# A change to a kernel

A Trainium2 kernel in raw Bass. Each change is traced through the code before it is run; then its result is given, and at the end why.

## The inputs

The reference program's inputs, by name, type and shape:

~~~text
x: float32 [3125, 160]
src: int32 [53125]
dst: int32 [53125]
edge_attr_16: float32 [53125, 16]
edge_attr_3: float32 [53125, 3]
edge_attr_4: float32 [53125, 4]
edge_attr_64: float32 [53125, 64]
edge_attr_8: float32 [53125, 8]
node_vec1: float32 [3125, 1]
L0_gnn_W_skip0: float32 [64, 96]
L0_gnn_W_skip1: float32 [32, 32]
L0_gnn_W_nl0: float32 [64, 64]
L0_gnn_W_nl1: float32 [32, 32]
L0_gnn_W_fc1: float32 [64, 64]
L0_gnn_W_fc2: float32 [64, 224]
L0_gnn_W_out_s: float32 [96, 96]
L0_gnn_W_out_v: float32 [128, 32]
L1_gnn_W_sc_s: float32 [64, 64]
L1_gnn_W_sc_v: float32 [32, 32]
L1_gnn_W1_s: float32 [64, 64]
L1_gnn_W1_v: float32 [32, 32]
L1_gnn_W2_s: float32 [96, 64]
L1_gnn_W2_v: float32 [96, 32]
L1_gnn_W3: float32 [96, 1]
L1_gnn_fcW1: float32 [8, 64]
L1_gnn_fcW2: float32 [64, 192]
L2_gnn_gamma_s: float32 [64]
L2_gnn_beta_s: float32 [64]
L2_gnn_gamma_v: float32 [32]
L2_gnn_Ws_src: float32 [64, 64]
L2_gnn_Wv_src: float32 [32, 32]
L2_gnn_Ws_dst: float32 [64, 64]
L2_gnn_Wv_dst: float32 [32, 32]
L2_gnn_W_rbf: float32 [16, 224]
L2_gnn_W_alpha: float32 [96, 64]
L2_gnn_alpha_dot: float32 [1, 4, 16]
L2_gnn_Ws_val: float32 [96, 64]
L2_gnn_Wv_val: float32 [128, 32]
L2_gnn_Wg: float32 [64, 32]
L2_gnn_w2_ss: float32 [64]
L2_gnn_w2_sv: float32 [64]
L2_gnn_w2_vs: float32 [32]
L2_gnn_w2_vv0: float32 [32]
L2_gnn_w2_vv1: float32 [32]
L2_gnn_Ws_vlin: float32 [96, 64]
L2_gnn_Wv_vlin: float32 [128, 32]
L2_gnn_Wps: float32 [64, 64]
L2_gnn_Wpv: float32 [32, 32]
L3_gnn_Wfc1: float32 [16, 64]
L3_gnn_Wfc2: float32 [64, 192]
L3_gnn_Wsc0: float32 [64, 64]
L3_gnn_Wsc1: float32 [32, 32]
L3_gnn_Wl1_0: float32 [64, 64]
L3_gnn_Wl1_1: float32 [32, 32]
L3_gnn_Wl2_s: float32 [96, 64]
L3_gnn_Wl2_v: float32 [96, 32]
L3_gnn_Wa: float32 [96, 1]
~~~

## The kernel

This version passes the check below. Parts that the changes do not touch are left out, as marked.

~~~python
from contextlib import ExitStack, contextmanager
import numpy as np
import concourse.bass as bass
from concourse import mybir
F32 = mybir.dt.float32
BF16 = mybir.dt.bfloat16
I32 = mybir.dt.int32
ALU = mybir.AluOpType
ACT = mybir.ActivationFunctionType
AX = mybir.AxisListType
P = 128
N, E = 3125, 53125
CS, CV = 64, 32
D = CS + 3 * CV
NT = -(-N // P)
# ... lines 16 to 19 left out
OCT = 8
TURNS = CHUNKS // OCT
HI = NT + 1
G = 4
SLOT = P * G
SLOTS = (E + NT * (SLOT - 1)) // SLOT
# ... lines 26 to 28 left out
WS, WD = 2 + 3 + 64, 2 + 4 + 8 + 16
PAIRS = SLOTS // 2
# ... lines 31 to 35 left out
class Steps:
    def __init__(self, eng, sem, before=0, per_turn=0, turn=0):
        self.eng, self.sem, self.n, self.per_turn = eng, sem, 0, per_turn
        self.base = turn * per_turn + before
    def did(self, ins):
        ins.then_inc(self.sem, 1)
        self.n += 1
        return self.n
    def wait(self, n):
        self.eng.wait_ge(self.sem, self.base + n)
    def then(self, ins):
        self.wait(self.did(ins))
    def end(self):
        assert not self.per_turn or self.n == self.per_turn, (self.n, self.per_turn)
def settle(eng, passed):
    eng.sem_inc(passed, 1)
# ... lines 52 to 60 left out
def spread(ap, axis, count):
    a = ap.unsqueeze(axis)
    shape = list(a.shape)
    shape[axis] = count
    return a.broadcast_to(shape)
def prepare(nc, d, s):
    with signals(nc) as signal, ExitStack() as ctx:
        def sb(name, shape, dt=F32):
            return ctx.enter_context(nc.sbuf_tensor(name, shape, dt))
# ... lines 70 to 94 left out
                    sp.dma_start(view[a], fill[:, 0:per * w]).then_inc(sem["stored"], 16)
# ... lines 96 to 98 left out
                sp.dma_start(d.keyrow[k].rearrange("(r x) -> r x", x=512), krow[k][:, :]).then_inc(sem["stored"], 16)
                sp.dma_start(d.hirow[k].rearrange("(r x) -> r x", x=512), hrow[k][:, :]).then_inc(sem["stored"], 16)
                stores += 2
            sp.wait_ge(sem["stored"], 16 * stores)
# ... lines 103 to 143 left out
def count_nodes(nc, s):
    with signals(nc) as signal, ExitStack() as ctx:
        def sb(name, shape, dt=F32):
            return ctx.enter_context(nc.sbuf_tensor(name, shape, dt))
# ... lines 148 to 154 left out
        first = [sb(f"tile_first{k}", [HI, 1]) for k in range(2)]
# ... lines 156 to 163 left out
        last = [sb(f"last{k}", [P, SLOTS]) for k in range(2)]
# ... lines 165 to 169 left out
        turned = s.bank[5]
# ... lines 171 to 257 left out
def place_edges(nc, d, s):
    widths = (WS, WD)
    with signals(nc) as signal, ExitStack() as ctx:
        def sb(name, shape, dt=F32):
            return ctx.enter_context(nc.sbuf_tensor(name, shape, dt))
        krow = [sb(f"krow{k}", [P, OCT * P]) for k in range(2)]
        hrow = [sb(f"hrow{k}", [HI, OCT * P]) for k in range(2)]
        pay = [sb(f"place_pay{k}", [P, OCT, widths[k]]) for k in range(2)]
# ... lines 266 to 279 left out
        passed = signal("place_passed")
        count = [s.bank[0][0:HI, 0:P], s.bank[1][0:HI, 0:P]]
# ... lines 282 to 296 left out
                                 ).then_inc(sem["pay_in", k], 16)
# ... lines 298 to 308 left out
        def _(pe):
            for k in range(2):
                pe.matmul(count[k], s.ident[0:HI, 0:HI], s.start[k][:, :], start=True, stop=False,
                          skip_group_check=True).then_inc(sem["count_added", k], 1)
            with pe.Fori(0, TURNS) as t:
                for c in range(OCT):
                    for k in range(2):
# ... lines 316 to 323 left out
                        pe.matmul(count[k], hot_hi[k][:, c, :], hot_lo[k][:, c, :], start=False, stop=False,
                                  skip_group_check=True).then_inc(sem["count_added", k], 1)
# ... lines 326 to 357 left out
                    dve.wait_ge(sem["pay_in", k], (t + 1) * 16)
# ... lines 359 to 375 left out
def outer_steps(dve, st, out, xs, xv, y, y0, w, tmp, cross, fresh):
    per = 128 if cross else 96
    comp = [out[:, :, 96 + per * i:96 + per * (i + 1)] for i in range(3)]
    vec = out[:, :, 96:96 + 3 * per].rearrange("p g (i c) -> p g i c", i=3)
    spread_y = lambda lo, hi, n: spread(y[:, :, lo:hi], 3, n)
    dots = tmp.dots
    st.did(dve.tensor_tensor(dots, xv[:, :, 0:3], spread_y(0, 3, CV), ALU.mult))
    if cross:
        st.did(dve.tensor_tensor(tmp.left, xv[:, :, 1:4], spread_y(2, 5, CV), ALU.mult))
        st.did(dve.tensor_tensor(tmp.right, xv[:, :, 2:5], spread_y(1, 4, CV), ALU.mult))
    if y0 is not None:
        xs0 = tmp.xs0 if w is not None else out[:, :, 0:CS]
        xv0 = tmp.xv0 if w is not None else vec[:, :, :, CS:CS + CV]
        st.did(dve.tensor_tensor(xs0, xs, spread(y0, 2, CS), ALU.mult))
        a = st.did(dve.tensor_tensor(xv0, xv[:, :, 0:3], spread(spread(y0, 2, 3), 3, CV), ALU.mult))
    else:
        xs0, xv0 = xs, xv[:, :, 0:3]
    st.wait(st.n)
    st.did(dve.tensor_tensor(tmp.sum2, dots[:, :, 0], dots[:, :, 1], ALU.add))
    if cross:
        target = tmp.left if w is not None else vec[:, :, :, 96:128]
        st.did(dve.tensor_tensor(target, tmp.left, tmp.right, ALU.subtract))
    st.wait(st.n)
    st.did(dve.tensor_tensor(tmp.dot if w is not None else out[:, :, CS:CS + CV], tmp.sum2, dots[:, :, 2], ALU.add))
    if w is None:
        st.did(dve.tensor_tensor(vec[:, :, :, 0:CS], spread(xs, 2, 3), spread_y(0, 3, CS), ALU.mult))
        st.wait(st.n)
        return
    fresh()
    st.did(dve.tensor_tensor(tmp.ws, w[:, :, CS:2 * CS], xs, ALU.mult))
    st.did(dve.tensor_tensor(out[:, :, 0:CS], w[:, :, 0:CS], xs0, ALU.mult))
    st.did(dve.tensor_tensor(vec[:, :, :, CS:CS + CV], spread(w[:, :, 128:160], 2, 3), xv0, ALU.mult))
    if cross:
        st.did(dve.tensor_tensor(vec[:, :, :, 96:128], spread(w[:, :, 192:224], 2, 3), tmp.left, ALU.mult))
    st.wait(st.n)
    st.did(dve.tensor_tensor(out[:, :, CS:CS + CV], w[:, :, 160:192], tmp.dot, ALU.mult))
    st.did(dve.tensor_tensor(vec[:, :, :, 0:CS], spread(tmp.ws, 2, 3), spread_y(0, 3, CS), ALU.mult))
# ... lines 413 to 418 left out
def edge_layer(nc, s, name, k, rows, table, agg, attr, y_at, y0_at, unit, cross, w1, w2, silu_scale):
# ... lines 420 to 423 left out
    at, kk = attr
    with signals(nc) as signal, ExitStack() as ctx:
        def sb(n, shape, dt=F32):
            return ctx.enter_context(nc.sbuf_tensor(f"{name}_{n}", shape, dt))
        def sem2(n):
            return [signal(f"{name}_{n}{b}") for b in range(2)]
        pay = [sb(f"pay{b}", [P, G, w_row]) for b in range(2)]
        nodes = [sb(f"nodes{b}", [P, G, width]) for b in range(2)]
        index = [sb(f"index{b}", [P, G], I32) for b in range(2)]
        out_row = [sb(f"out_row{b}", [P, 1], I32) for b in range(2)]
        rel = [sb(f"rel{b}", [P, G]) for b in range(2)]
        y5 = [sb(f"y5{b}", [P, G, 5]) for b in range(2)]
        y0 = [sb(f"y0{b}", [P, G]) for b in range(2)]
# ... lines 437 to 444 left out
        at_in = sb("attr_t", [kk, SLOT])
# ... lines 446 to 448 left out
        pay_in, turned, at_copied, hid_made, bent_made, hid_copied, w_made = (sem2(n) for n in (
            "pay_in", "turned", "attr_copied", "hid_made", "bent_made", "hid_copied", "w_made"))
        index_steps, gathered, squared, rooted, product_steps, summed, acc_made, stored, row_copied = (
            sem2(n) for n in ("index_steps", "gathered", "squared", "rooted", "product_steps", "summed", "acc_made",
                              "stored", "row_copied"))
# ... lines 454 to 456 left out
        passed = signal(f"{name}_passed")
        w_ps = [s.pair[b][:, :].rearrange("p (g c) -> p g c", g=G) for b in range(2)]
        turn_ps, hid_ps = s.bank[4], s.bank[5]
# ... lines 460 to 499 left out
        def _(act):
            def front(b, t):
                if unit:
                    act.wait_ge(squared[b], t + 1)
                    act.activation(norm[b][:, :], norm2[b][:, :], ACT.Sqrt).then_inc(rooted[b], 1)
                act.wait_ge(turned[b], t + 1)
                act.activation(at_in[:, :], turn_ps[0:kk, :], ACT.Copy).then_inc(at_copied[b], 1)
                act.wait_ge(hid_made[b], t + 1)
                if silu_scale is None:
                    act.activation(hid[:, :], hid_ps[0:CS, :], ACT.Relu).then_inc(hid_copied[b], 1)
                else:
                    act.wait_ge(hid_copied[1 - b], t + b)
                    act.activation(bent[:, :], hid_ps[0:CS, :], ACT.Tanh, scale=silu_scale / 2).then_inc(bent_made[b], 1)
# ... lines 513 to 518 left out
        def _(pe):
            def front(b, t):
                pe.wait_ge(pay_in[b], 16 * (t + 1))
                pe.wait_ge(at_copied[1 - b], t + b)
                settle(pe, passed)
                for g in range(G):
                    mm = pe.transpose(turn_ps[0:kk, g * P:(g + 1) * P], pay[b][:, g, at:at + kk], s.ident[:, :])
                mm.then_inc(turned[b], 1)
                pe.wait_ge(at_copied[b], t + 1)
                pe.wait_ge(hid_copied[1 - b], t + b)
                settle(pe, passed)
                pe.matmul(hid_ps[0:CS, :], w1, at_in[:, :], start=True, stop=True).then_inc(hid_made[b], 1)
                pe.wait_ge(hid_copied[b], t + 1)
                pe.wait_ge(product_steps[b], PRODUCT_STEPS * t)
                for g in range(G):
                    mm = pe.matmul(w_ps[b][:, g, 0:nw], hid[:, g * P:(g + 1) * P], w2, start=True, stop=True,
                                   skip_group_check=True)
                mm.then_inc(w_made[b], 1)
            def back(b, t):
                pe.wait_ge(product_steps[b], PRODUCT_STEPS * (t + 1))
                pe.wait_ge(acc_made[b], t)
                for g in range(G):
                    mm = pe.matmul(sum_ps[b], hot[b][:, g, :], msg[b][:, g, :], start=(g == 0), stop=(g == G - 1))
                mm.then_inc(summed[b], 1)
# ... lines 543 to 552 left out
        def _(dve):
            def indices(b, t):
                cols = bass.ds(2 * t + b, 1)
                dve.wait_ge(pay_in[b], 16 * (t + 1))
                dve.wait_ge(gathered[b], 16 * G * t)
                dve.wait_ge(product_steps[b], PRODUCT_STEPS * t)
                st = Steps(dve, index_steps[b], 0, INDEX_STEPS, t)
                st.did(dve.tensor_scalar(index[b][:, :], pay[b][:, :, 1], float(N - 1), None, ALU.min))
                st.did(dve.tensor_scalar(rel[b][:, :], pay[b][:, :, 0], s.tile_key[k][:, cols], None, ALU.subtract))
                st.did(dve.tensor_copy(y5[b][:, :, 0:3], pay[b][:, :, y_at:y_at + 3]))
                st.did(dve.tensor_copy(y5[b][:, :, 3:5], pay[b][:, :, y_at:y_at + 2]))
                if y0_at is not None:
                    st.did(dve.tensor_copy(y0[b][:, :], pay[b][:, :, y0_at]))
                if unit:
                    st.did(dve.tensor_tensor(sq[b][:, :, :], pay[b][:, :, y_at:y_at + 3], pay[b][:, :, y_at:y_at + 3],
                                             ALU.mult))
                    st.wait(st.n)
                    dve.tensor_reduce(norm2[b][:, :], sq[b][:, :, :], AX.X, ALU.add).then_inc(squared[b], 1)
                st.end()
            def product(b, t):
                st = Steps(dve, product_steps[b], 0, PRODUCT_STEPS, t)
                dve.wait_ge(index_steps[b], INDEX_STEPS * (t + 1))
                dve.wait_ge(product_steps[1 - b], PRODUCT_STEPS * (t + b))
                dve.wait_ge(summed[b], t)
                st.did(dve.tensor_tensor(hot[b][:, :, :], spread(s.lane[:, :], 1, G), spread(rel[b][:, :], 2, P),
                                         ALU.is_equal))
                y = y5[b]
                if unit:
                    dve.wait_ge(rooted[b], t + 1)
                    st.then(dve.reciprocal(inv[:, :], norm[b][:, :]))
                    st.then(dve.tensor_tensor(yn[:, :, :], y5[b][:, :, :], spread(inv[:, :], 2, 5), ALU.mult))
                    y = yn
                dve.wait_ge(gathered[b], 16 * G * (t + 1))
                outer_steps(dve, st, msg[b][:, :, :], nodes[b][:, :, 0:CS],
                            nodes[b][:, :, CS:width].rearrange("p g (i c) -> p g i c", c=CV), y[:, :, :],
                            y0[b][:, :] if y0_at is not None else None, w_ps[b], tmp, cross,
                            lambda: dve.wait_ge(w_made[b], t + 1))
                st.end()
# ... lines 591 to 625 left out
def node_stage(nc, d, s, wt, layer):
    fw = {0: 480, 1: 384, 2: 164, 3: 384}.get(layer, 0)
    vw = 128 if layer == 0 else 96
    with signals(nc) as signal, ExitStack() as ctx:
        def sb(n, shape, dt=F32):
            return ctx.enter_context(nc.sbuf_tensor(f"node{layer}_{n}", shape, dt))
# ... lines 632 to 637 left out
        sig = sb("sig", [P, 96])
# ... lines 639 to 653 left out
        passed = signal(f"node{layer}_passed")
        ev = {n: signal(f"node{layer}_{n}") for n in names}
        turn_ps, x_ps, z_ps = s.bank[0], s.bank[1], s.bank[2]
# ... lines 657 to 665 left out
        def _(sp):
            with sp.Fori(0, NT) as t:
                at = sp.snap(t * P)
# ... lines 669 to 677 left out
        def _(pool):
            with pool.Fori(0, NT) as t:
                at = pool.snap(t * P)
# ... lines 681 to 694 left out
        def _(pe):
            with pe.Fori(0, NT) as t:
                if layer in (0, 1, 3):
# ... lines 698 to 700 left out
                    for i in range(3):
                        mm = pe.transpose(turn_ps[0:vw, P * (i + 1):P * (i + 2)], agg[:, 96 + vw * i:96 + vw * (i + 1)],
# ... lines 703 to 709 left out
                if layer == 0:
# ... lines 711 to 713 left out
                    for i in range(3):
                        mm = pe.matmul(conv_ps[:, 96 + CV * i:96 + CV * (i + 1)], agg_t[:, P * (i + 1):P * (i + 2)],
                                       wt["out0_v"], start=False, stop=(i == 2), skip_group_check=True)
                    mm.then_inc(ev["mixed"], 1)
                if layer in (1, 3):
# ... lines 719 to 725 left out
                    pe.matmul(conv_ps[:, D:D + 1], agg_t[0:96, 0:P], out_s[:, CS:CS + 1], start=True, stop=True,
                              skip_group_check=True).then_inc(ev["mixed"], 1)
                if layer == 2:
# ... lines 729 to 735 left out
                    pe.matmul(conv_ps[:, CS:D], agg_t[0:96, P:2 * P], wt["two_out_v"], start=True, stop=True,
                              skip_group_check=True).then_inc(ev["mixed"], 1)
                if layer < 3:
# ... lines 739 to 744 left out
                    pe.transpose(z_ps[0:96, P:2 * P], z_from[:, CS:D], s.ident[:, :]).then_inc(ev["z_turned"], 1)
# ... lines 746 to 748 left out
                    for n, (ws, wv) in enumerate(wt["tables"][layer + 1]):
                        pe.matmul(table_ps[:, D * n:D * n + CS], z_t[0:CS, 0:P], ws, start=True, stop=True,
                                  skip_group_check=True)
                        mm = pe.matmul(table_ps[:, D * n + CS:D * (n + 1)], z_t[:, P:2 * P], wv, start=True, stop=True,
                                       skip_group_check=True)
                    mm.then_inc(ev["tabled"], 1)
        @block.scalar
        def _(act):
            with act.Fori(0, NT) as t:
                if layer in (0, 1, 3):
                    act.wait_ge(ev["agg_turned"], t + 1)
                    act.activation(agg_t[0:96, 0:P], turn_ps[0:96, 0:P], ACT.Copy).then_inc(ev["agg_copied"], 1)
                    act.activation(agg_t[0:vw, P:], turn_ps[0:vw, P:], ACT.Copy).then_inc(ev["agg_copied"], 1)
                    act.wait_ge(ev["x_turned"], t + 1)
                    act.activation(x_t[0:CS, 0:P], x_ps[0:CS, 0:P], ACT.Copy).then_inc(ev["x_copied"], 1)
                    act.activation(x_t[:, P:], x_ps[0:96, P:2 * P], ACT.Copy).then_inc(ev["x_copied"], 1)
                if layer == 0:
                    act.wait_ge(ev["mixed"], t + 1)
                    act.activation(sig[:, :], conv_ps[:, 0:96], ACT.Sigmoid).then_inc(ev["sig_made"], 1)
                if layer == 1:
                    act.wait_ge(ev["sines"], 2 * (t + 1))
                    act.activation(small[:, 10:12], small[:, 8:10], ACT.Sin).then_inc(ev["sig_made"], 1)
                if layer == 2:
                    act.wait_ge(ev["agg_turned"], t + 1)
                    act.activation(agg_t[0:CS, 0:P], turn_ps[0:CS, 0:P], ACT.Copy).then_inc(ev["agg_copied"], 1)
                    act.activation(agg_t[0:96, P:2 * P], turn_ps[0:96, P:2 * P], ACT.Copy).then_inc(ev["agg_copied"], 1)
# ... lines 775 to 780 left out
                if layer < 3:
                    act.wait_ge(ev["z_turned"], t + 1)
                    act.activation(z_t[0:CS, 0:P], z_ps[0:CS, 0:P], ACT.Copy).then_inc(ev["z_copied"], 1)
                    act.activation(z_t[:, P:], z_ps[0:96, P:2 * P], ACT.Copy).then_inc(ev["z_copied"], 1)
        @block.vector
        def _(dve):
            with dve.Fori(0, NT) as t:
# ... lines 788 to 791 left out
                if layer == 0:
                    dve.wait_ge(ev["sig_made"], t + 1)
# ... lines 794 to 799 left out
                if layer in (1, 3):
                    dve.wait_ge(ev["mixed"], t + 1)
                if layer == 1:
# ... lines 803 to 810 left out
                    dve.tensor_scalar(scalar(8), scalar(2), -1.0, np.pi / 2, ALU.mult, ALU.add).then_inc(ev["sines"], 1)
                    dve.tensor_scalar(scalar(9), scalar(5), 3.1415925, -3.1415925, ALU.min, ALU.max
                                      ).then_inc(ev["sines"], 1)
                    dve.wait_ge(ev["sig_made"], t + 1)
# ... lines 815 to 828 left out
                if layer == 2:
# ... lines 830 to 832 left out
                    heads = agg[:, 0:160].rearrange("p (h c) -> p h c", h=4)
# ... lines 834 to 836 left out
                    dve.tensor_tensor(gated[:, CS:D].rearrange("p (h c) -> p h c", h=4), heads[:, :, 16:40],
                                      spread(small[:, 4:8], 2, 24), ALU.mult).then_inc(ev["sines"], 1)
                    dve.wait_ge(ev["mixed"], t + 1)
# ... lines 840 to 852 left out
                if layer == 1:
# ... lines 854 to 862 left out
                    dve.tensor_scalar(scalar(7), scalar(0), 1.0 / CV, EPS, ALU.mult, ALU.add).then_inc(ev["varied2"], 1)
# ... lines 864 to 868 left out
                    dve.tensor_tensor(z[:, 0:CS], gated[:, 0:CS], wt["beta_s"], ALU.add).then_inc(ev["z_made"], 1)
# ... lines 870 to 874 left out
                for n in range(len(tables)):
# ... lines 876 to 878 left out
                    else:
                        st.did(dve.tensor_copy(out[n][:, 0:D], src))
                        dve.tensor_copy(out[n][:, D:WRAP], src[:, CS:CS + 2 * CV]).then_inc(ev["tables_made"], 1)
                if st.n:
                    st.wait(st.n)
                st.end()
ROUND = 1.5 * 2.0 ** 23
TURN = []
_left = 2 * np.pi
for _bits in (8, 8):
    _scale = 2.0 ** (_bits - 1 - np.floor(np.log2(_left)))
    TURN.append(float(np.floor(_left * _scale) / _scale))
    _left -= TURN[-1]
TURN.append(float(_left))
NODE_STEPS = {-1: 1, 0: 6, 1: 24, 2: 7, 3: 11}
def attention_edges(nc, d, s, wt):
    k = 1
    with signals(nc) as signal, ExitStack() as ctx:
        def sb(n, shape, dt=F32):
            return ctx.enter_context(nc.sbuf_tensor(f"att_{n}", shape, dt))
        def sem(n):
            return signal(f"att_{n}")
        pay = [sb(f"pay{b}", [P, G, WD]) for b in range(2)]
        here = [sb(f"here{b}", [P, G, WRAP]) for b in range(2)]
        there = [sb(f"there{b}", [P, G, WRAP]) for b in range(2)]
        index = [sb(f"index{b}", [P, 2, G], I32) for b in range(2)]
# ... lines 905 to 934 stand in the diff
        block = ctx.enter_context(nc.Block())
        @block.sync
        def _(sp):
            def load(b, t):
# ... lines 939 to 945 stand in the diff
                to_value = values[bass.ds(j, 1)].rearrange("a p f -> (a p) f")
                to_logit = logits[bass.ds(j, 1)].rearrange("a p f -> (a p) f")
                sp.wait_ge(logit_steps[b], LOGIT * (t + 1))
                sp.dma_start(to_logit, logit[b][:, :, :].rearrange("p g w -> p (g w)")).then_inc(stored[b], 16)
                sp.wait_ge(value_made[b], t + 1)
                sp.dma_start(to_value, value[b][:, :, :].rearrange("p g w -> p (g w)")).then_inc(stored[b], 16)
            load(0, 0)
# ... lines 953 to 956 left out
                load(1, t + 1)
                store(1, t)
            store(0, PAIRS - 1)
            store(1, PAIRS - 1)
            for b in range(2):
                sp.wait_ge(stored[b], 32 * PAIRS)
# ... lines 963 to 969 stand in the diff
                    for g in range(G):
                        pool.indirect_dma_start(out=rows[:, g, :], out_offset=None, in_=table,
                                                in_offset=bass.IndirectOffsetOnAxis(ap=index[b][:, e, g:g + 1], axis=0)
                                                ).then_inc(gathered[b], 16)
            with pool.Fori(0, PAIRS) as t:
                gather(0, t)
# ... lines 976 to 1023 stand in the diff
                            pe.wait_ge(copied[b], 2 * G * t + 2 * (g - 1))
                        pe.transpose(m_ps[g % 2][0:96, 0:P], m[:, g, 0:96], s.ident[:, :])
                        for i in range(3):
                            mm = pe.transpose(m_ps[g % 2][:, P * (i + 1):P * (i + 2)], m[:, g, 96 + P * i:96 + P * (i + 1)],
# ... lines 1028 to 1093 stand in the diff
                dve.wait_ge(logit_steps[1 - b], LOGIT * (t + b))
# ... lines 1095 to 1129 stand in the diff
    with signals(nc) as signal, ExitStack() as ctx:
        def sb(n, shape, dt=F32):
            return ctx.enter_context(nc.sbuf_tensor(f"max_{n}", shape, dt))
        ak = sb("rows", [P, run, 5])
        new_key = sb("new_key", [P, run + 1])
        fwd = [sb(f"fwd{h}", [P, run]) for h in range(4)]
        bwd = [sb(f"bwd{h}", [P, run]) for h in range(4)]
# ... lines 1137 to 1139 left out
        row = {n: sb(f"row_{n}", [4, P]) for n in ("first", "last", "head", "tail", "single", "from_left", "from_right",
# ... lines 1141 to 1143 left out
        sem = {n: signal(f"max_{n}") for n in ("rows_in", "steps", "rows_made", "cols_made", "stored",
# ... lines 1145 to 1147 left out
        def _(sp):
            sp.dma_start(ak[:, :, :], d.logit.rearrange("(p r) w -> p r w", p=P)).then_inc(sem["rows_in"], 16)
            sp.wait_ge(sem["steps"], STEPS)
            sp.dma_start(d.best.rearrange("(p r) w -> p r w", p=P), best[:, :, :]).then_inc(sem["stored"], 16)
            sp.wait_ge(sem["stored"], 16)
        @block.tensor
        def _(pe):
            pe.wait_ge(sem["ends_made"], 2)
            for n in range(4):
                mm = pe.matmul(s.bank[n][0:4, 0:P], ends[:, n, :], s.ident[:, :], start=True, stop=True)
            mm.then_inc(sem["rows_made"], 1)
            pe.wait_ge(sem["moved_made"], 4)
            for n, (name, at) in enumerate((("key_left", 0), ("key_right", 1), ("in_left", 0), ("in_right", 1))):
                mm = pe.matmul(s.bank[4 + n][:, 0:4], moved[name][:, at:at + P], s.ident[0:4, 0:4], start=True, stop=True)
            mm.then_inc(sem["cols_made"], 1)
        @block.vector
        def _(dve):
            st = Steps(dve, sem["steps"])
# ... lines 1166 to 1206 left out
            for name, at, src in (("key_left", 1, "last"), ("key_right", 0, "first"), ("in_left", 1, "run_f"),
                                  ("in_right", 0, "run_b")):
                dve.tensor_copy(moved[name][:, at:at + P], row[src][:, :]).then_inc(sem["moved_made"], 1)
# ... lines 1210 to 1223 left out
def attention_sums(nc, d, s):
    k = 1
    with signals(nc) as signal, ExitStack() as ctx:
        def sb(n, shape, dt=F32):
            return ctx.enter_context(nc.sbuf_tensor(f"sum_{n}", shape, dt))
        def pair(n):
            return [signal(f"sum_{n}{b}") for b in range(2)]
        fw = D + 4
        value = [sb(f"value{b}", [P, G, D]) for b in range(2)]
        logit = [sb(f"logit{b}", [P, G, 5]) for b in range(2)]
# ... lines 1234 to 1240 left out
        loaded, lead_steps, exped, msg_steps, summed, acc_made, stored, row_copied = (pair(n) for n in (
            "loaded", "lead_steps", "exped", "msg_steps", "summed", "acc_made", "stored", "row_copied"))
        zeroed = signal("sum_zeroed")
        passed = signal("sum_passed")
# ... lines 1245 to 1260 left out
        def _(pool):
            with pool.Fori(0, PAIRS) as t:
                for b in range(2):
                    pool.wait_ge(acc_made[b], t + 1)
                    settle(pool, passed)
                    pool.indirect_dma_start(out=d.agg[2], out_offset=bass.IndirectOffsetOnAxis(ap=out_row[b][:, 0:1], axis=0),
                                            in_=acc[b][:, :], in_offset=None, bounds_check=NPAD - 1, oob_is_err=False
                                            ).then_inc(stored[b], 16)
            for b in range(2):
                pool.wait_ge(stored[b], 16 * PAIRS)
# ... lines 1271 to 1278 left out
        def _(pe):
            with pe.Fori(0, PAIRS) as t:
                for b in range(2):
                    pe.wait_ge(msg_steps[b], MSG * (t + 1))
                    pe.wait_ge(acc_made[b], t)
                    for g in range(G):
                        mm = pe.matmul(sum_ps[b], hot[b][:, g, :], msg[b][:, g, :], start=(g == 0), stop=(g == G - 1))
                    mm.then_inc(summed[b], 1)
        @block.vector
        def _(dve):
# ... lines 1289 to 1299 left out
            def weigh(b, t):
# ... lines 1301 to 1303 left out
                heads = G * 4
# ... lines 1305 to 1308 left out
            def carry(b, t):
                col = bass.ds(2 * t + b, 1)
                dve.wait_ge(summed[b], t + 1)
                dve.wait_ge(stored[b], 16 * t)
# ... lines 1313 to 1333 left out
def memory(nc, ctx):
    def sb(name, shape, dt=F32):
        return ctx.enter_context(nc.sbuf_tensor(name, shape, dt))
    s = Parts()
    s.ident, s.before, s.after, s.lane, s.ones = (sb(n, [P, P]) for n in ("ident", "before", "after", "lane_f", "ones"))
# ... lines 1339 to 1343 left out
    s.out_row = [sb(f"out_row{k}", [P, SLOTS], I32) for k in range(2)]
    s.degree = sb("degree", [P, HI])
    s.attr = sb("node_attr", [P, NT])
    s.pair = [ctx.enter_context(nc.psum_tensor(f"pair{i}", [P, 1024], F32)) for i in range(4)]
    s.bank = [s.pair[i // 2][:, i % 2 * 512:i % 2 * 512 + 512] for i in range(8)]
    return s
WEIGHTS = {
# ... lines 1351 to 1357 stand in the diff
    "hid0": (64, 64), "paths0": (64, 224), "hid1": (8, 64), "paths1": (64, 192), "hid3": (16, 64), "paths3": (64, 192),
    "val_t": (64, 96), "gate": (64, 32), "depth_s": (96, 1), "depth_v": (128, 1),
    "gamma_s": (128, 64), "beta_s": (128, 64), "gamma_v": (128, 96), "alpha_dot": (128, 64),
}
def weights(nc, ctx, d, s):
    w = {n: ctx.enter_context(nc.sbuf_tensor(f"w_{n}", list(shape), F32)) for n, shape in WEIGHTS.items()}
    conv = 1.0 / (8 * 96 ** 0.5)
# ... lines 1365 to 1374 left out
    scaled += [("first_v", 96, 128, 0, 32, 1 / ROOT2), ("depth_s", 64, 96, 0, 1, 1 / ROOT3),
               ("depth_v", 96, 128, 0, 1, 1 / ROOT2)]
    with signals(nc) as signal, ExitStack() as inner:
        loaded, steps, gated = (signal(f"weights_{n}") for n in ("loaded", "steps", "gated"))
# ... lines 1379 to 1393 left out
        def _(pe):
            pe.wait_ge(loaded, 16 * (len(WEIGHTS) + 1))
            pe.matmul(s.bank[0][0:96, 0:32], w["val_t"][:, :], w["gate"][:, :], start=True, stop=True).then_inc(gated, 1)
# ... lines 1397 to 1403 left out
            st.did(dve.tensor_copy(w["first_s"][:, 128:160], s.bank[0][0:96, 0:32]))
            st.wait(st.n)
            st.did(dve.tensor_scalar(w["first_s"][64:96, :], w["first_s"][64:96, :], 1 / ROOT3, None, ALU.mult))
            st.did(dve.tensor_scalar(w["second_s"][:, :], w["second_s"][:, :], w["depth_s"][:, 0:1], None, ALU.mult))
            st.did(dve.tensor_scalar(w["second_v"][:, :], w["second_v"][:, :], w["depth_v"][:, 0:1], None, ALU.mult))
            st.wait(st.n)
    wt = {n: t[:, :] for n, t in w.items()}
    wt["tables"] = [[(wt[f"tab{n}_s"], wt[f"tab{n}_v"]) for n in names] for names in (["0"], ["1"], ["2a", "2b"], ["3"])]
    return wt
def program(nc, d):
    with ExitStack() as ctx:
        s = memory(nc, ctx)
        prepare(nc, d, s)
        wt = weights(nc, ctx, d, s)
# ... lines 1418 to 1433 left out
def tensors(nc, dram):
# ... lines 1435 to 1437 left out
    d.attrs = [dram(f"attrs{k}", [CHUNKS, P, (WS, WD)[k] - 2], F32, "ExternalInput") for k in range(2)]
# ... lines 1439 to 1441 left out
    d.weights = {n: dram(f"weight_{n}", [m] if n in row else [k, 128 if n == "first_s" else m], F32, "ExternalInput")
# ... lines 1443 to 1445 left out
    d.sorted_d = dram("sorted_d", [ROWS, WD], F32, "Internal")
# ... lines 1447 to 1452 left out
    d.value = dram("value", [ROWS, D], F32, "Internal")
    d.logit = dram("logit", [ROWS, 5], F32, "Internal")
    d.best = dram("best", [ROWS, 4], F32, "Internal")
    return d
def component_major(a):
    v = a[:, CS:].reshape(-1, CV, 3).transpose(0, 2, 1).reshape(-1, 3 * CV)
    return np.concatenate([a[:, :CS], v], axis=1)
def blocks(w):
    out = np.zeros((3 * CV, 3 * CV), w.dtype)
# ... lines 1462 to 1467 stand in the diff
        out[:, i, :, i, :] = w.reshape(4, 8, CV)
    return out.reshape(96, 96)
def laid_out(a):
    a = {n: np.asarray(v) for n, v in a.items()}
    def rows(x, n, fill):
        return np.concatenate([x, np.full((n - x.shape[0],) + x.shape[1:], fill, x.dtype)])
    m = {}
    for k, name in enumerate(("src", "dst")):
        key = rows(a[name], EPAD, NPAD)
        m[f"key_cols{k}"] = np.ascontiguousarray(key.reshape(CHUNKS, P).T)
        m[f"key_rows{k}"] = key.reshape(-1, 512)
    for k, names in enumerate((("edge_attr_3", "edge_attr_64"), ("edge_attr_4", "edge_attr_8", "edge_attr_16"))):
        m[f"attrs{k}"] = rows(np.concatenate([a[n] for n in names], axis=1), EPAD, 1).reshape(CHUNKS, P, -1)
    m["node_vec"] = np.ascontiguousarray(rows(a["node_vec1"], NPAD, 1).reshape(NT, P).T)
    m["x_rows"] = rows(component_major(a["x"]), NPAD, 0)
    g = lambda n: a[n]
    w = {
        "skip0_s": g("L0_gnn_W_skip0"), "skip0_v": blocks(g("L0_gnn_W_skip1")), "out0_s": g("L0_gnn_W_out_s"),
        "out0_v": g("L0_gnn_W_out_v"),
        "skip1_s": g("L1_gnn_W_sc_s"), "skip1_v": blocks(g("L1_gnn_W_sc_v")),
# ... lines 1488 to 1494 stand in the diff
        "tab1_s": g("L1_gnn_W1_s"), "tab1_v": blocks(g("L1_gnn_W1_v")),
        "tab2a_s": g("L2_gnn_Ws_src"), "tab2a_v": blocks(g("L2_gnn_Wv_src")),
        "tab2b_s": g("L2_gnn_Ws_dst"), "tab2b_v": blocks(g("L2_gnn_Wv_dst")),
        "tab3_s": g("L3_gnn_Wl1_0"), "tab3_v": blocks(g("L3_gnn_Wl1_1")),
        "hid0": g("L0_gnn_W_fc1"), "paths0": g("L0_gnn_W_fc2"), "hid1": g("L1_gnn_fcW1"), "paths1": g("L1_gnn_fcW2"),
        "hid3": g("L3_gnn_Wfc1"), "paths3": g("L3_gnn_Wfc2"),
        "val_t": np.ascontiguousarray(g("L2_gnn_Ws_val").T), "gate": g("L2_gnn_Wg"),
        "depth_s": np.concatenate([g("L2_gnn_w2_ss"), g("L2_gnn_w2_vv0")])[:, None],
        "depth_v": np.concatenate([g("L2_gnn_w2_sv"), g("L2_gnn_w2_vs"), g("L2_gnn_w2_vv1")])[:, None],
        "gamma_s": g("L2_gnn_gamma_s"), "beta_s": g("L2_gnn_beta_s"),
        "gamma_v": np.concatenate([g("L2_gnn_gamma_v")] * 3), "alpha_dot": g("L2_gnn_alpha_dot").reshape(-1),
    }
    m.update({f"weight_{n}": np.ascontiguousarray(v) for n, v in w.items()})
    return m
def kernel(**inputs):
# ... lines 1510 to 1512 left out
    d = tensors(nc, lambda name, shape, dt, kind: nc.dram_tensor(name, list(shape), dt, kind=kind).ap())
    program(nc, d)
    r = run_bass_kernel_spmd(nc, [laid_out(inputs)], core_ids=[0])
    x = r.results[0]["new_x"][:N]
    v = x[:, CS:].reshape(N, 3, CV).transpose(0, 2, 1).reshape(N, 3 * CV)
    return np.concatenate([x[:, :CS], v], axis=1)
~~~

## The check

Each version is built for the chip and then run in the instruction-level simulator with its race detector on. The run must end, and the outputs must be finite and agree with the reference within bounds. A version can fail by a data race, a semaphore race, a deadlock, NaN or inf, wrong values, a read of memory that it has not written, or a refusal by the build. The simulator fills memory that was never written with NaN and refuses most reads of bytes that still belong to an earlier tile.

## Change 1, to the kernel above

~~~diff
--- before.py
+++ after.py
@@ -905,30 +905,33 @@
         own = [sb(f"own{b}", [P, G]) for b in range(2)]
         y5 = [sb(f"y5{b}", [P, G, 5]) for b in range(2)]
         y0 = [sb(f"y0{b}", [P, G]) for b in range(2)]
+        keys = [sb(f"keys{b}", [P, G]) for b in range(2)]
         logit = [sb(f"logit{b}", [P, G, 5]) for b in range(2)]
         value = [sb(f"value{b}", [P, G, D]) for b in range(2)]
         feat = sb("feat", [P, G, WRAP])
-        m = sb("m", [P, G, 480])
+        m1 = [sb(f"m1{b}", [P, G, 480]) for b in range(2)]
+        m2 = [sb(f"m2{b}", [P, G, 480]) for b in range(2)]
         m_t = [sb(f"m_t{h}", [P, 512]) for h in range(2)]
-        at_in = sb("attr_t", [16, SLOT])
-        sig = sb("sig", [P, G, 96])
+        at_in = sb("pay_t", [G * WD, P])
+        sig = [sb(f"sig{b}", [P, G, 96]) for b in range(2)]
         lin = sb("lin", [P, G, CS])
         lrelu = sb("lrelu", [P, G, CS])
         dotted = sb("dotted", [P, G, CS])
         vv = sb("vv", [P, G, 5, CV])
         tmp = product_scratch(sb, "att")
         pair = lambda n: [sem(f"{n}{b}") for b in range(2)]
-        pay_in, index_steps, gathered, product_steps, stored, value_made, logit_steps = (pair(n) for n in (
-            "pay_in", "index_steps", "gathered", "product_steps", "stored", "value_made", "logit_steps"))
-        turned, at_copied, w_made, m_turned, m_copied, mixed, sig_made, gate_steps, m2_steps, m2_turned, m2_copied, mixed2 = (
-            pair(n) for n in ("turned", "attr_copied", "w_made", "m_turned", "m_copied", "mixed", "sig_made",
-                              "gate_steps", "m2_steps", "m2_turned", "m2_copied", "mixed2"))
+        (pay_in, address_steps, vector_steps, gathered, product_steps, stored, value_made, logit_steps, turned,
+         at_copied, w_made, m_turned, m_copied, mixed, sig_made, gate_steps, m2_steps, m2_turned, m2_copied, mixed2) = (
+            pair(n) for n in ("pay_in", "address_steps", "vector_steps", "gathered", "product_steps", "stored",
+                              "value_made", "logit_steps", "turned", "attr_copied", "w_made", "m_turned", "m_copied",
+                              "mixed", "sig_made", "gate_steps", "m2_steps", "m2_turned", "m2_copied", "mixed2"))
         passed = sem("passed")
         w_ps = s.pair[0][:, :].rearrange("p (g c) -> p g c", g=G)
-        turn_ps = s.bank[2]
         m_ps = [s.bank[4], s.bank[5]]
         mix_ps = s.pair[3][:, :].rearrange("p (g c) -> p g c", g=G)
-        INDEX, PRODUCT, GATE, M2, LOGIT = 7, 15, 2, 9, 4
+        mix2_ps = [s.bank[2 + g // 3][:, D * (g % 3):D * (g % 3 + 1)] for g in range(G)]
+        turn_ps = s.bank[3][0:G * WD, 256:256 + P]
+        ADDRESS, VECTOR, PRODUCT, GATE, M2, LOGIT = 3, 4, 15, 2, 9, 5
         loads = d.sorted_d.rearrange("(j p g) w -> j p (g w)", p=P, g=G)
         values = d.value.rearrange("(j p g) w -> j p (g w)", p=P, g=G)
         logits = d.logit.rearrange("(j p g) w -> j p (g w)", p=P, g=G)
@@ -939,7 +942,9 @@
                 src = loads[bass.ds(sp.snap(2 * t + b), 1)].rearrange("a p f -> (a p) f")
                 sp.wait_ge(turned[b], t)
                 settle(sp, passed)
-                sp.wait_ge(index_steps[b], INDEX * t)
+                sp.wait_ge(address_steps[b], ADDRESS * t)
+                settle(sp, passed)
+                sp.wait_ge(vector_steps[b], VECTOR * t)
                 sp.dma_start(pay[b][:, :, :].rearrange("p g w -> p (g w)"), src).then_inc(pay_in[b], 16)
             def store(b, t):
                 j = sp.snap(2 * t + b)
@@ -963,7 +968,7 @@
         @block.gpsimd
         def _(pool):
             def gather(b, t):
-                pool.wait_ge(index_steps[b], INDEX * (t + 1))
+                pool.wait_ge(address_steps[b], ADDRESS * (t + 1))
                 pool.wait_ge(product_steps[b], PRODUCT * t)
                 settle(pool, passed)
                 for e, (rows, table) in enumerate(((there[b], d.table2s), (here[b], d.table2d))):
@@ -976,48 +981,60 @@
                 gather(1, t)
         @block.scalar
         def _(act):
-            def front(b, t):
+            def copy_attr(b, t):
                 act.wait_ge(turned[b], t + 1)
-                act.activation(at_in[:, :], turn_ps[0:16, :], ACT.Copy).then_inc(at_copied[b], 1)
+                act.activation(at_in[:, :], turn_ps, ACT.Copy).then_inc(at_copied[b], 1)
             def copy_m(b, t, signal, signals):
                 for g in range(G):
                     act.wait_ge(signal[b], G * t + g + 1)
                     act.activation(m_t[g % 2][0:96, 0:P], m_ps[g % 2][0:96, 0:P], ACT.Copy).then_inc(signals[b], 1)
                     act.activation(m_t[g % 2][:, P:], m_ps[g % 2][:, P:], ACT.Copy).then_inc(signals[b], 1)
-            def back(b, t):
-                copy_m(b, t, m_turned, m_copied)
+            def gates(b, t):
                 act.wait_ge(mixed[b], t + 1)
-                act.wait_ge(m2_steps[1 - b], M2 * (t + b))
-                act.activation(sig[:, :, :], mix_ps[:, :, CS:CS + 96], ACT.Sigmoid).then_inc(sig_made[b], 1)
-                copy_m(b, t, m2_turned, m2_copied)
+                act.wait_ge(m2_steps[b], M2 * t)
+                act.activation(sig[b][:, :, :], mix_ps[:, :, CS:CS + 96], ACT.Sigmoid).then_inc(sig_made[b], 1)
+            def copy_value(b, t):
                 act.wait_ge(mixed2[b], t + 1)
                 act.wait_ge(stored[b], 32 * t)
-                act.activation(value[b][:, :, :], mix_ps[:, :, 0:D], ACT.Copy).then_inc(value_made[b], 1)
-            front(0, 0)
+                act.activation(value[b][:, 0:3, :], s.bank[2][:, 0:3 * D].rearrange("p (g c) -> p g c", g=3), ACT.Copy)
+                act.activation(value[b][:, 3, :], mix2_ps[3], ACT.Copy).then_inc(value_made[b], 1)
+            copy_attr(0, 0)
+            copy_m(0, 0, m_turned, m_copied)
+            copy_attr(1, 0)
+            gates(0, 0)
             with act.Fori(0, PAIRS - 1) as t:
-                front(1, t)
-                back(0, t)
-                front(0, t + 1)
-                back(1, t)
-            front(1, PAIRS - 1)
-            back(0, PAIRS - 1)
-            back(1, PAIRS - 1)
+                copy_m(1, t, m_turned, m_copied)
+                copy_attr(0, t + 1)
+                gates(1, t)
+                copy_m(0, t, m2_turned, m2_copied)
+                copy_value(0, t)
+                copy_m(0, t + 1, m_turned, m_copied)
+                copy_attr(1, t + 1)
+                gates(0, t + 1)
+                copy_m(1, t, m2_turned, m2_copied)
+                copy_value(1, t)
+            copy_m(1, PAIRS - 1, m_turned, m_copied)
+            gates(1, PAIRS - 1)
+            for b in range(2):
+                copy_m(b, PAIRS - 1, m2_turned, m2_copied)
+                copy_value(b, PAIRS - 1)
         @block.tensor
         def _(pe):
             def front(b, t):
                 pe.wait_ge(pay_in[b], 16 * (t + 1))
                 pe.wait_ge(at_copied[1 - b], t + b)
-                for g in range(G):
-                    mm = pe.transpose(turn_ps[0:16, g * P:(g + 1) * P], pay[b][:, g, 14:30], s.ident[:, :])
-                mm.then_inc(turned[b], 1)
+                if not isinstance(t, int):
+                    pe.wait_ge(value_made[b], t)
+                settle(pe, passed)
+                pe.transpose(turn_ps, pay[b][:, :, :].rearrange("p g w -> p (g w)"), s.ident[:, :]).then_inc(turned[b], 1)
                 pe.wait_ge(at_copied[b], t + 1)
                 pe.wait_ge(product_steps[1 - b], PRODUCT * (t + b))
+                settle(pe, passed)
                 for g in range(G):
-                    mm = pe.matmul(w_ps[:, g, 0:224], at_in[:, g * P:(g + 1) * P], wt["rbf"], start=True, stop=True,
-                                   skip_group_check=True)
+                    mm = pe.matmul(w_ps[:, g, 0:224], at_in[:, :], wt["rbf"][:, 224 * g:224 * (g + 1)], start=True,
+                                   stop=True, skip_group_check=True)
                 mm.then_inc(w_made[b], 1)
-            def turn_and_mix(b, t, ready, count, signal, copied, done, mix):
-                pe.wait_ge(ready[b], count * (t + 1))
+            def turn_and_mix(b, t, m, signal, copied, mix, free):
                 for g in range(G + 1):
                     if g < G:
                         if g >= 2:
@@ -1028,66 +1045,83 @@
                                               s.ident[:, :])
                         mm.then_inc(signal[b], 1)
                     if g > 0:
+                        if g == 1:
+                            free()
                         pe.wait_ge(copied[b], 2 * G * t + 2 * g)
                         mm = mix(g - 1, m_t[(g - 1) % 2])
-                mm.then_inc(done[b], 1)
+                return mm
             def first_mix(g, mt):
                 mm = pe.matmul(mix_ps[:, g, 0:D], mt[0:96, 0:P], wt["first_s"], start=True, stop=True, skip_group_check=True)
                 for i in range(3):
-                    mm = pe.matmul(mix_ps[:, g, D + CV * i:D + CV * (i + 1)], mt[:, P * (i + 1):P * (i + 2)], wt["first_v"],
-                                   start=True, stop=True, skip_group_check=True)
+                    mm = pe.matmul(mix_ps[:, g, D + CV * i:D + CV * (i + 1)], mt[:, P * (i + 1):P * (i + 2)],
+                                   wt["first_v"], start=True, stop=True, skip_group_check=True)
                 return mm
             def second_mix(g, mt):
-                heads = mix_ps[:, g, 0:D].rearrange("p (h c) -> p h c", h=4)
+                heads = mix2_ps[g].rearrange("p (h c) -> p h c", h=4)
                 mm = pe.matmul(heads[:, :, 0:16], mt[0:96, 0:P], wt["second_s"], start=True, stop=True, skip_group_check=True)
                 for i in range(3):
                     mm = pe.matmul(heads[:, :, 16 + 8 * i:24 + 8 * i], mt[:, P * (i + 1):P * (i + 2)], wt["second_v"],
                                    start=True, stop=True, skip_group_check=True)
                 return mm
-            def back(b, t):
-                pe.wait_ge(value_made[1 - b], t + b)
-                turn_and_mix(b, t, product_steps, PRODUCT, m_turned, m_copied, mixed, first_mix)
-                pe.wait_ge(logit_steps[b], LOGIT * t + 1)
-                pe.wait_ge(gate_steps[b], GATE * (t + 1))
-                turn_and_mix(b, t, m2_steps, M2, m2_turned, m2_copied, mixed2, second_mix)
+            def first(b, t):
+                def free():
+                    if b or not isinstance(t, int):
+                        pe.wait_ge(logit_steps[1 - b], LOGIT * (t + b - 1) + 1)
+                        pe.wait_ge(gate_steps[1 - b], GATE * (t + b))
+                pe.wait_ge(product_steps[b], PRODUCT * (t + 1))
+                turn_and_mix(b, t, m1[b], m_turned, m_copied, first_mix, free).then_inc(mixed[b], 1)
+            def second(b, t):
+                pe.wait_ge(m2_steps[b], M2 * (t + 1))
+                turn_and_mix(b, t, m2[b], m2_turned, m2_copied, second_mix,
+                             lambda: pe.wait_ge(value_made[1 - b], t + b)).then_inc(mixed2[b], 1)
             front(0, 0)
+            first(0, 0)
+            front(1, 0)
             with pe.Fori(0, PAIRS - 1) as t:
-                front(1, t)
-                back(0, t)
+                first(1, t)
                 front(0, t + 1)
-                back(1, t)
-            front(1, PAIRS - 1)
-            back(0, PAIRS - 1)
-            back(1, PAIRS - 1)
+                second(0, t)
+                first(0, t + 1)
+                front(1, t + 1)
+                second(1, t)
+            first(1, PAIRS - 1)
+            second(0, PAIRS - 1)
+            second(1, PAIRS - 1)
         @block.vector
         def _(dve):
-            def indices(b, t):
+            def addresses(b, t):
                 dve.wait_ge(pay_in[b], 16 * (t + 1))
                 dve.wait_ge(gathered[b], 2 * 16 * G * t)
+                dve.wait_ge(product_steps[b], PRODUCT * t)
+                st = Steps(dve, address_steps[b], 0, ADDRESS, t)
+                st.did(dve.tensor_scalar(index[b][:, 0, :], pay[b][:, :, 1], float(N - 1), None, ALU.min))
+                st.then(dve.tensor_scalar(own[b][:, :], pay[b][:, :, 0], 2.0, 0.0, ALU.subtract, ALU.max))
+                st.did(dve.tensor_scalar(index[b][:, 1, :], own[b][:, :], float(N - 1), None, ALU.min))
+                st.end()
+            def vectors(b, t):
                 dve.wait_ge(m2_steps[b], M2 * t)
-                st = Steps(dve, index_steps[b], 0, INDEX, t)
-                st.did(dve.tensor_scalar(index[b][:, 0, :], pay[b][:, :, 1], float(N - 1), None, ALU.min))
-                st.did(dve.tensor_scalar(own[b][:, :], pay[b][:, :, 0], 2.0, 0.0, ALU.subtract, ALU.max))
-                dve.wait_ge(stored[b], 32 * t)
-                st.did(dve.tensor_copy(logit[b][:, :, 4], pay[b][:, :, 0]))
+                dve.wait_ge(logit_steps[b], LOGIT * t)
+                st = Steps(dve, vector_steps[b], 0, VECTOR, t)
+                st.did(dve.tensor_copy(keys[b][:, :], pay[b][:, :, 0]))
                 st.did(dve.tensor_copy(y5[b][:, :, 0:3], pay[b][:, :, 3:6]))
                 st.did(dve.tensor_copy(y5[b][:, :, 3:5], pay[b][:, :, 3:5]))
                 st.did(dve.tensor_copy(y0[b][:, :], pay[b][:, :, 2]))
-                st.wait(2)
-                st.did(dve.tensor_scalar(index[b][:, 1, :], own[b][:, :], float(N - 1), None, ALU.min))
+                st.wait(st.n)
                 st.end()
             def product(b, t):
+                vectors(b, t)
                 st = Steps(dve, product_steps[b], 0, PRODUCT, t)
-                dve.wait_ge(index_steps[b], INDEX * (t + 1))
                 dve.wait_ge(gathered[b], 2 * 16 * G * (t + 1))
-                dve.wait_ge(m2_turned[1 - b], G * (t + b))
-                dve.wait_ge(m2_steps[1 - b], M2 * (t + b))
+                dve.wait_ge(m_turned[b], G * t)
+                if b or not isinstance(t, int):
+                    dve.wait_ge(product_steps[1 - b], PRODUCT * (t + b))
+                    dve.wait_ge(m2_steps[b], M2 * t)
                 st.then(dve.tensor_tensor(feat[:, :, :], here[b][:, :, :], there[b][:, :, :], ALU.add))
-                outer_steps(dve, st, m[:, :, :], feat[:, :, 0:CS],
+                outer_steps(dve, st, m1[b][:, :, :], feat[:, :, 0:CS],
                             feat[:, :, CS:].rearrange("p g (i c) -> p g i c", c=CV), y5[b][:, :, :], y0[b][:, :],
                             w_ps, tmp, True, lambda: dve.wait_ge(w_made[b], t + 1))
                 st.end()
-            def finish(b, t):
+            def finish(b, t, last=False):
                 lg = Steps(dve, logit_steps[b], 0, LOGIT, t)
                 gt = Steps(dve, gate_steps[b], 0, GATE, t)
                 dve.wait_ge(mixed[b], t + 1)
@@ -1095,35 +1129,40 @@
                 dve.wait_ge(sig_made[b], t + 1)
                 lg.did(dve.tensor_copy(lin[:, :, :], mix_ps[:, :, 0:CS]))
                 gt.did(dve.tensor_tensor(vv[:, :, 0:3, :], mix_ps[:, :, D:D + 96].rearrange("p g (i c) -> p g i c", i=3),
-                                         spread(sig[:, :, CS:96], 2, 3), ALU.mult))
+                                         spread(sig[b][:, :, CS:96], 2, 3), ALU.mult))
                 gt.wait(gt.n)
                 gt.did(dve.tensor_copy(vv[:, :, 3:5, :], vv[:, :, 0:2, :]))
                 gt.wait(gt.n)
                 st = Steps(dve, m2_steps[b], 0, M2, t)
-                dve.wait_ge(m_turned[b], G * (t + 1))
-                dve.wait_ge(product_steps[b], PRODUCT * (t + 1))
-                outer_steps(dve, st, m[:, :, :], sig[:, :, 0:CS], vv[:, :, :, :], y5[b][:, :, :], y0[b][:, :],
+                dve.wait_ge(m2_turned[b], G * t)
+                if not last:
+                    dve.wait_ge(product_steps[1 - b], PRODUCT * (t + b + 1))
+                else:
+                    dve.wait_ge(m2_steps[1 - b], M2 * (t + 1))
+                outer_steps(dve, st, m2[b][:, :, :], sig[b][:, :, 0:CS], vv[:, :, :, :], y5[b][:, :, :], y0[b][:, :],
                             None, tmp, True, None)
                 st.end()
                 lg.wait(lg.n)
                 lg.then(dve.scalar_tensor_tensor(lrelu[:, :, :], lin[:, :, :], 0.2, lin[:, :, :], ALU.mult, ALU.max))
                 lg.then(dve.tensor_tensor(dotted[:, :, :], lrelu[:, :, :], spread(wt["alpha_dot"], 1, G), ALU.mult))
+                dve.wait_ge(stored[b], 32 * t)
+                lg.did(dve.tensor_copy(logit[b][:, :, 4], keys[b][:, :]))
                 lg.then(dve.tensor_reduce(logit[b][:, :, 0:4], dotted[:, :, :].rearrange("p g (h c) -> p g h c", h=4),
                                           AX.X, ALU.add))
                 lg.end()
-            indices(0, 0)
+            addresses(0, 0)
+            addresses(1, 0)
+            product(0, 0)
             with dve.Fori(0, PAIRS - 1) as t:
-                indices(1, t)
-                product(0, t)
+                product(1, t)
+                addresses(0, t + 1)
                 finish(0, t)
-                indices(0, t + 1)
-                product(1, t)
+                product(0, t + 1)
+                addresses(1, t + 1)
                 finish(1, t)
-            indices(1, PAIRS - 1)
-            product(0, PAIRS - 1)
+            product(1, PAIRS - 1)
             finish(0, PAIRS - 1)
-            product(1, PAIRS - 1)
-            finish(1, PAIRS - 1)
+            finish(1, PAIRS - 1, last=True)
 BIG = 1e38
 def segment_max(nc, d, s):
     run = ROWS // P
@@ -1351,7 +1390,7 @@
     "skip0_s": (64, 96), "skip0_v": (96, 96), "out0_s": (96, 96), "out0_v": (128, 32),
     "skip1_s": (64, 64), "skip1_v": (96, 96), "out1_s": (96, 65), "out1_v": (96, 32),
     "skip3_s": (64, 64), "skip3_v": (96, 96), "out3_s": (96, 65), "out3_v": (96, 32),
-    "rbf": (16, 224), "first_s": (96, 160), "first_v": (128, 32), "second_s": (96, 64), "second_v": (128, 32),
+    "rbf": (G * WD, G * 224), "first_s": (96, 160), "first_v": (128, 32), "second_s": (96, 64), "second_v": (128, 32),
     "two_out_s": (64, 64), "two_out_v": (96, 96),
     "tab0_s": (64, 64), "tab0_v": (96, 96), "tab1_s": (64, 64), "tab1_v": (96, 96), "tab2a_s": (64, 64),
     "tab2a_v": (96, 96), "tab2b_s": (64, 64), "tab2b_v": (96, 96), "tab3_s": (64, 64), "tab3_v": (96, 96),
@@ -1462,6 +1501,12 @@
     for i in range(3):
         out[CV * i:CV * (i + 1), CV * i:CV * (i + 1)] = w
     return out
+def of_row(w, at):
+    k, m = w.shape
+    out = np.zeros((G, WD, G, m), w.dtype)
+    for g in range(G):
+        out[g, at:at + k, g] = w
+    return out.reshape(G * WD, G * m)
 def head_blocks(w):
     out = np.zeros((4, 3, 8, 3, CV), w.dtype)
     for i in range(3):
@@ -1488,7 +1533,7 @@
         "out1_s": np.concatenate([g("L1_gnn_W2_s"), g("L1_gnn_W3")], axis=1), "out1_v": g("L1_gnn_W2_v"),
         "skip3_s": g("L3_gnn_Wsc0"), "skip3_v": blocks(g("L3_gnn_Wsc1")),
         "out3_s": np.concatenate([g("L3_gnn_Wl2_s"), g("L3_gnn_Wa")], axis=1), "out3_v": g("L3_gnn_Wl2_v"),
-        "rbf": g("L2_gnn_W_rbf"), "first_s": np.concatenate([g("L2_gnn_W_alpha"), g("L2_gnn_Ws_val")], axis=1),
+        "rbf": of_row(g("L2_gnn_W_rbf"), 14), "first_s": np.concatenate([g("L2_gnn_W_alpha"), g("L2_gnn_Ws_val")], axis=1),
         "first_v": g("L2_gnn_Wv_val"), "second_s": g("L2_gnn_Ws_vlin"), "second_v": g("L2_gnn_Wv_vlin"),
         "two_out_s": g("L2_gnn_Wps"), "two_out_v": head_blocks(g("L2_gnn_Wpv")),
         "tab0_s": g("L0_gnn_W_nl0"), "tab0_v": blocks(g("L0_gnn_W_nl1")),
~~~

### Trace

1. Diff, hunk by hunk.
   - Allocations: `keys`, `m1`, `m2` and `sig` become or are pairs. `at_in` is [G * WD, P] = [120, 128].
   - Semaphores: `index_steps` splits into `address_steps` and `vector_steps`.
   - PSUM: `mix2_ps` is bank 2 columns 0:480 for g 0..2 and bank 3 columns 0:160 for g 3. `turn_ps` is bank 3, partitions 0:120, columns 256:384. Constants are ADDRESS 3, VECTOR 4, LOGIT 5.
   - Sync: `load` waits for `turned`, `address_steps` and `vector_steps`.
   - Pool: `gather` waits for `address_steps`.
   - ScalarE: `front`/`back` become `copy_attr`, `gates`, `copy_value`, in a software-pipelined order.
   - TensorE: one transpose in `front`, a new `value_made[b]` wait, then `first` and `second` with `free` callbacks.
   - VectorE: `addresses`, `vectors`, `product`, `finish(last)` in a new order.
   - Host: `rbf` becomes (120, 896) through `of_row`.

2. Shapes and banks. WD = 2+4+8+16 = 30, so the transpose input [128, 120] gives [120, 128], matching `turn_ps` and `at_in`. The w matmul has K = 120, M = 128, N = 224. `w_ps` has 256 columns per g, two per bank, so each output stays in one bank. `of_row` puts W_rbf at rows 30g+14..30g+29 and columns 224g.., and the kernel takes `wt["rbf"][:, 224 * g:224 * (g + 1)]`. This selects edge g of each partition. D*3 = 480 ≤ 512 columns, so g 0..2 fit bank 2. Bank 3 holds 0:160 and 256:384, which are disjoint. The scaling lines 1365 to 1374 are left out, so any scaling of `rbf` cannot be checked.

3. Space. `m` grows from 7680 to 30720 bytes per partition, `sig` by 1536, `rbf` by 2688, `keys` by 32, and `at_in` shrinks by 1536. Growth is near 25.8 KB. The total includes left-out lines and cannot be formed. The visible attention buffers come to some 80 KB or less with scratch, far under 208 KiB, so nothing visible points to exhaustion.

4. Step counts. `addresses` does index 0, own, index 1: 3. `vectors` does keys, two y5 copies, y0: 4. `finish` on `lg` does lin, lrelu, dotted, key column, reduce: 5. The `st.end()` assertions are met for these. The index 1 instruction reads `own` after `st.then`, which waits on the write.

5. Prologue by hand, all t = 0 as Python ints.
   - VectorE runs addresses(0,0), addresses(1,0), product(0,0). The conditional waits in product are skipped, and `m_turned[0] >= 0` passes.
   - TensorE front(0,0): `at_copied[1] >= 0` passes and the `value_made` wait is skipped because `isinstance(t, int)`. It transposes, so turned[0]=1. ScalarE copy_attr(0,0) gives at_copied[0]=1, and w_made[0]=1 follows.
   - first(0,0): product_steps[0] reaches 15. Four turn and mix rounds pair with copy_m(0,0), m_copied[0] reaches 8, mixed[0]=1.
   - front(1,0): at_copied[0] >= 1 and product_steps[0] >= 15 pass, giving turned[1]=1, w_made[1]=1. ScalarE then does copy_attr(1,0) and gates(0,0): sig_made[0]=1.
   The prologue completes, with value_made[0] = value_made[1] = 0.

6. Loop, trip 0, first call. PE first(1, t) waits product_steps[1] >= 15, supplied by VectorE product(1,0). Its free callback at g == 1 waits logit_steps[0] >= 5*(0+1-1)+1 = 1 and gate_steps[0] >= 2. Does VectorE get there? Its order is product(1,t), addresses(0,t+1), finish(0,t). addresses(0,1) needs pay_in[0] >= 32, whose load needs turned[0] >= 1, address_steps[0] >= 3 and vector_steps[0] >= 4, all already reached. The line that calls load(0, t+1) is left out. finish(0,0) then has mixed[0] and sig_made[0] at 1 and product_steps[1] at 15. The callback is satisfied and mixed[1]=1.

7. Loop, trip 0, second PE call: `front(0, t + 1)`. The loop variable is a run-time value, so `if not isinstance(t, int): pe.wait_ge(value_made[b], t)` emits a wait. Inside front the argument is t+1 = 1 and b = 0, so TensorE waits for value_made[0] >= 1. Who supplies that increment? Only `copy_value(0, t)` with `.then_inc(value_made[b], 1)` on its second ACTIVATE, once per call. copy_value(0,0) begins with `act.wait_ge(mixed2[b], t + 1)`, that is mixed2[0] >= 1. mixed2[0] is incremented only by second(0,0). In the TensorE body `second(0, t)` stands after `front(0, t + 1)`, on the same engine, so it cannot issue while the wait holds.

8. Is there another path to the increment? ScalarE in trip 0 runs copy_m(1,0), then `copy_attr(0, t + 1)`, which waits turned[0] >= 2. That is raised by the very transpose behind the wait of step 7. So ScalarE also stands before copy_value(0,0). The cycle closes twice: TensorE waits for value_made[0], and ScalarE waits for turned[0] and, later, mixed2[0]. No prologue call raises value_made, and the store in sync only waits on it.

9. Is the loop really entered? SLOTS = (53125 + 25*511)//512 = 65900//512 = 128, PAIRS = 64, so the loop runs 63 trips. The same index error would hold for front(1, t+1): it asks value_made[1] >= t+1, whose producer second(1,t) is the next call. A middle trip never occurs.

10. The remaining engines at the stall. VectorE finishes finish(0,0) and then meets product(0,1), whose fresh callback waits w_made[0] >= 2, behind the same TensorE wait. Sync's store(0,0) waits value_made[0] >= 1. Every engine is idle.

11. Could a race be met earlier? Bank 3 is written only by front transposes before the stall. front(1,0) waits at_copied[0] >= 1, so ScalarE has read the first one. `mix_ps` is rewritten by first(1,0) only after the lin copy and the gate steps. These follow sig_made[0], so ScalarE's read is over too. `m_ps` reuse is held by `copied` 8 from the preceding mix. `at_in` is rewritten only after turned[1], raised after the w matmuls in TensorE program order, and the Trainium skill states that MATMULs complete in program order. `m1[0]` and `m1[1]` are separate, and `tmp` reuse follows product_steps and m2_steps waits. No earlier conflict appears.

12. Weighing: the shapes, counts and prologue hold, while the `value_made[b]` wait in `front` demands a result that its own engine produces one call later. This is certain on every schedule and falls in the first trip of the attention loop. The forecast is a hang in attention_edges, with TensorE waiting for value_made[0] >= 1. An unseen scaling of `rbf` would only matter to values never reached.

Verdict before the run: it deadlocks (chance of passing: 3 in 100).

### Result

The version deadlocked.

~~~text
DeadlockException: Deadlock detected!
simulate(): machine quiescent with 10 timeline(s) still parked — deadlock:
  Core 0: ACT waits for PE, PE waits for ACT.
  The program has branches, so an instruction said to be still to come may never run.
  Core 0: ACT is stuck at I-2801 (Activation, kernel.py:986): att_turned0 (Sem116) is 1 and must be >= 2. PE I-3058 (Matmult, kernel.py:1029) would add 1, but comes 1 instruction after I-3057, where PE is stuck.
  Core 0: PE is stuck at I-3057 (EventSemaphore, just before kernel.py:1029): att_value_made0 (Sem112) is 0 and must be >= 1. ACT I-2826 (Activation, kernel.py:1000) would add 1, but comes 14 instructions after I-2801, where ACT is stuck; 1 more instruction would add to it.
  Core 0: SP is stuck at I-5097 (FusedRegOps, just before kernel.py:956): att_value_made0 (Sem112) is 0 and must be >= 1. ACT I-2826 (Activation, kernel.py:1000) would add 1, but comes 14 instructions after I-2801, where ACT is stuck; 1 more instruction would add to it.
  Core 0: PL is stuck at I-2723 (EventSemaphore, just before kernel.py:976): att_address_steps1 (Sem103
~~~

## Trying a fix

Steps 7 and 8 found this: PE stands at `att_value_made0` 0 of 1, ACT at `att_turned0` 1 of 2, and SP's `store(0, 0)` also lacks `value_made[0]`. Bank 3 needs the previous `second` copied: `value_made[1 - b]` at `t - 1 + b`, for both values of `b`.

~~~diff
--- before.py
+++ after.py
@@ -1025,5 +1025,5 @@
                 pe.wait_ge(at_copied[1 - b], t + b)
                 if not isinstance(t, int):
-                    pe.wait_ge(value_made[b], t)
+                    pe.wait_ge(value_made[1 - b], t - 1 + b)
                 settle(pe, passed)
                 pe.transpose(turn_ps, pay[b][:, :, :].rearrange("p g w -> p (g w)"), s.ident[:, :]).then_inc(turned[b], 1)
~~~

`front(0, t + 1)` now asks `value_made[1] >= t`, raised after `second(1, t - 1)`; `front(1, t + 1)` asks `value_made[0] >= t + 1`, raised after `second(0, t)`. Both producers precede the wait on TensorE and ScalarE, and bank 3 stays protected. A walk of a middle trip and the epilogue closes no cycle. Risks are later faults: the first ACTIVATE of `copy_value` carries no increment, and a left-out scaling of `rbf` may not fit its new shape. Chance of passing: 74 in 100.

The patched version passed the check.

The run confirms that the hang is gone and that neither risk of the forecast, the ACTIVATE without an increment or the scaling of `rbf`, fails this check; the patched version was not run on a chip. The patch cures the fault and gives up no part of the change: ScalarE issues the awaited `copy_value` before the `copy_m` that the preceding `first` needs. The walk of a middle trip guessed at the left-out load calls.

## Why change 1 failed

The rule that decides the case follows from the code: an in-order queue cannot pass a wait whose count is fed only by its own later work. Before the change no such wait was needed. `turn_ps` had bank 2, both mixes wrote `mix_ps` in the last pair of banks, and `at_copied` alone guarded the transpose's bank.

A chip would hang as well (not run): the Trainium skill's page on debugging hangs lists unsatisfiable semaphore waits as a cause.

The trace in hindsight. The forecast of the trace was right, and steps 7 and 8 decided it. Step 10 also placed Sync correctly. Recounted: 65900 // 512 = 128, 64 pairs, 63 trips; space growth 23040 + 1536 + 2688 + 32 - 1536 = 25760 bytes. Step 3's figure of 80 KB rested partly on scratch in left-out lines, and step 2 left the scaling of `rbf` open. The patched version keeps both the buffers and the new `rbf`, so neither fails this check. Step 9's parallel demand in `front(1, t + 1)` is removed by the same repaired line.

To carry over. When a software-pipelined loop is reordered and a new wait guards a shared PSUM bank, work out with real indices which earlier call on that engine feeds the awaited count. If the producer is a later call in the same stream, the first trip hangs.
